# A change to a kernel

A Trainium2 kernel in raw Bass. Each change is traced through the code before it is run; then its result is given, and at the end why.

## The inputs

From the reference program:

~~~python
kernel_name = 'mk_macaron_d1_jaxref_r8_4761d8'
_drawn_inputs = setup_inputs
def setup_inputs(seed: int=0):
    np.random.seed(seed)
    _w = jnp.asarray
    def _L0_attn_setup():
        import jax, jax.numpy as jnp
        import numpy as np
        B, S, D = (2, 256, 256)
        H = 16
        HD = D // H
        key = jax.random.key(seed)
        ks = jax.random.split(key, 6)
        s = 1.0 / np.sqrt(D)
        return {'inputs': jax.random.normal(ks[0], (B, S, D), dtype=jnp.float32), 'w_q': jax.random.normal(ks[1], (D, D), dtype=jnp.float32) * s, 'w_k': jax.random.normal(ks[2], (D, D), dtype=jnp.float32) * s, 'w_v': jax.random.normal(ks[3], (D, D), dtype=jnp.float32) * s, 'w_o': jax.random.normal(ks[4], (D, D), dtype=jnp.float32) * s, 'b_o': jax.random.normal(ks[5], (D,), dtype=jnp.float32) * 0.02}
    _L0_attn_in = _L0_attn_setup()
    def _L0_ffn_setup():
        import jax, jax.numpy as jnp
        import numpy as np
        NUM_EXPERTS = 8
        TOP_K = 2
        key = jax.random.key(seed)
        ks = jax.random.split(key, 5)
        B, L, D, H = (2, 256, 256, 512)
        return {'layer_input': jax.random.normal(ks[0], (B, L, D), jnp.float32), 'router_weight': jax.random.normal(ks[1], (NUM_EXPERTS, D), jnp.float32) * 0.02, 'w_in': jax.random.normal(ks[2], (NUM_EXPERTS, 2 * H, D), jnp.float32) * 0.02, 'w_out': jax.random.normal(ks[3], (NUM_EXPERTS, D, H), jnp.float32) * 0.02, 'bias': jax.random.normal(ks[4], (D,), jnp.float32) * 0.02}
    _L0_ffn_in = _L0_ffn_setup()
    _d = {'L0_attn_inputs': _L0_attn_in['inputs'], 'L0_attn_w_q': _L0_attn_in['w_q'], 'L0_attn_w_k': _L0_attn_in['w_k'], 'L0_attn_w_v': _L0_attn_in['w_v'], 'L0_attn_w_o': _L0_attn_in['w_o'], 'L0_attn_b_o': _L0_attn_in['b_o'], 'L0_ffn_router_weight': _L0_ffn_in['router_weight'], 'L0_ffn_w_in': _L0_ffn_in['w_in'], 'L0_ffn_w_out': _L0_ffn_in['w_out'], 'L0_ffn_bias': _L0_ffn_in['bias']}
    _x0 = _d['L0_attn_inputs']
    _d['L0_attn_inputs'] = jax.random.normal(jax.random.fold_in(jax.random.key(seed), 1), (4, 256, 256), dtype=_x0.dtype)
    del _x0
    return _d
def setup_inputs(seed=0):
    import zlib
    import numpy as np
    out = dict(_drawn_inputs(seed))
    spreads = {}
    factors = {'L0_attn_b_o': 2.732,
     'L0_ffn_router_weight': 3.912,
     'L0_ffn_w_in': 3.387,
     'L0_ffn_w_out': 3.394}
    for name, (base, spread) in spreads.items():
        noise = np.random.default_rng([zlib.crc32(name.encode()), seed]).standard_normal(out[name].shape)
        drawn = base * np.exp(spread * noise) if base else spread * noise
        out[name] = jnp.asarray(drawn.astype(out[name].dtype))
    for name, factor in factors.items():
        out[name] = (out[name] * factor).astype(out[name].dtype)
    return out
~~~

## The kernel

This version passes the check below. Parts that the changes do not touch are left out, as marked.

~~~python
from contextlib import ExitStack
import numpy as np
import concourse.bass as bass
from concourse import mybir
ALU = mybir.AluOpType
ACT = mybir.ActivationFunctionType
F32 = mybir.dt.float32
F16 = mybir.dt.float16
BF16 = mybir.dt.bfloat16
I32 = mybir.dt.int32
U32 = mybir.dt.uint32
F32R = mybir.dt.float32r
AX_X = mybir.AxisListType.X
P = 128
BATCH, SEQ, D = 4, 256, 256
T = BATCH * SEQ
TILES = T // P
DK = D // P
E, TOPK, H = 8, 2, 512
HK = H // P
HEADS, HD = 16, 16
HPC = P // HD
HPAIRS = HEADS // 2
CPAIRS = HPC // 2
SLAG = 2
BLOCKS = (TOPK * T + E * (P - 1)) // P
EVEN, ODD = (BLOCKS + 1) // 2, BLOCKS // 2
LAST = 2
# ... lines 29 to 31 left out
PE_ROWS = (((1, 1), (2, 1), (3, 1), (3, 0)), ((1, 1), (2, 1), (3, 1)))
DVE_ROWS = tuple(tuple((i, k) for i in range(T // P // 2) for k in range(TOPK) if (i, k) not in rows) for rows in PE_ROWS)
PAIRS = TOPK * TILES
NEG = -1.0e30
AHEAD = 4
FULL = TOPK * T // P
PEELED = 7
LOOPED = (BLOCKS - 2 - PEELED) // 2
AFTER = PEELED + 2 * LOOPED
EARLY = 3
CONSTS = 24
IDENT_CONSTS = 3
KSLOTS = 2
P_SCALE = 2.0 ** 15
VBANK = (3, 4, 5, 6, 5, 6, 5, 6)
VALUES = {1: (0, 2), 2: (2, 4), 3: (4, 6), 4: (6, 8)}
THIRDS = {2: (0, 2), 3: (2, 4), 4: (4, 6), 5: (6, 8)}
VSLOTS = 4
GROUPS = (range(0, TILES // 2), range(TILES // 2, TILES - 2), range(TILES - 2, TILES))
LBANK = (3, 7, 2)
# ... lines 52 to 62 left out
TPAIRS = TILES // 2
EPS = 1e-5
def build(nc, x_in, wq_in, wk_in, wv_in, wo_in, bo_in, wr_in, win_in, wout_in, bias_in, out):
    with ExitStack() as ctx:
        def sb(name, shape, dt=F32):
            return ctx.enter_context(nc.sbuf_tensor(name, shape, dt))
        def sem(name):
            return ctx.enter_context(nc.semaphore(name))
        bank = [ctx.enter_context(nc.psum_tensor(f"bank{i}", [P, 512], F32)) for i in range(8)]
        gate_dram = nc.dram_tensor("gate_scratch", (TOPK * T, 1), F32, kind="Internal").ap()
        xn_dram = nc.dram_tensor("xn_scratch", (T, D), F32, kind="Internal").ap()
        y_dram = nc.dram_tensor("y_scratch", (TOPK * T + BLOCKS * P, D), F32, kind="Internal").ap()
        w_hi = sb("w_hi", [P, E, DK, 2 * H], F32R)
        with ExitStack() as room:
            w_raw = room.enter_context(nc.sbuf_tensor("w_raw", [P, E, DK, 2 * H], F32))
        w_lo = sb("w_lo", [P, E, DK, 2 * H], F32R)
        with ExitStack() as room:
            slot_hot = [room.enter_context(nc.sbuf_tensor(f"slot_hot{k}", [P, TILES, P], F32R)) for k in range(LAST)]
        with ExitStack() as room:
# ... lines 82 to 88 stand in the diff
            wq, wk, wv, wo = [room_sb(name, [P, DK, D]) for name in ("wq", "wk", "wv", "wo")]
        w_out = sb("w_out", [P, E, HK, D])
        ctxT = wv
        xT_hi = [sb(f"xT_hi{u}", [P, DK, P], F32R) for u in range(2)]
        xT_lo = [sb(f"xT_lo{u}", [P, DK, P], F32R) for u in range(2)]
        q_hi, q_lo = xT_hi, xT_lo
        with ExitStack() as room:
            pT = [room_sb(f"pT{u}", [P, 2 * 3 * 2, P], F16) for u in range(2)]
# ... lines 97 to 102 stand in the diff
            room_sb("block_place", [P, 2 * 2 * D + 2 * H])
            gT_hi = room_sb("gT_hi", [P, HK, P], F32R)
            gT_lo = room_sb("gT_lo", [P, HK, P], F32R)
            wo_hi = [room_sb(f"wo_hi{u}", [P, HK, D], F32R) for u in range(2)]
            wo_lo = room_sb("wo_lo", [P, HK, D], F32R)
            gated_last = [room_sb(f"gated_last{part}", [P, D], F32R) for part in range(2)]
        with ExitStack() as room:
            gated_before = [room_sb("gated_before0", [P, D], F32R), room_sb("y_place", [P, D]),
                            room_sb("gated_before1", [P, D], F32R)]
        gated_rows = [gated_before[0::2], gated_last]
        arena = sb("arena", [P, 2 * 2 * D + 2 * H + 2 * HK * P + 3 * HK * D + 2 * D])
        def view(base, at, shape, dt=F32, names="abc"):
            words = int(np.prod(shape)) // (1 if dt in (F32, F32R) else 2)
            v = base[:, at:at + words]
            if dt != F32:
                v = v.bitcast(dt)
            if len(shape) > 1:
                dims = names[:len(shape)]
                v = v.rearrange(f"p ({' '.join(dims)}) -> p {' '.join(dims)}", **dict(zip(dims[1:], shape[1:])))
            return v, at + words
        w_out_words = w_out[:, :, :, :].rearrange("p e c d -> p (e c d)")
        xn, at = view(arena, 0, [TILES, D])
        xn_late = view(arena, at, [TILES, D])[0]
        xnT, at = view(arena, at, [DK, T])
        row_hot, at_hot = view(arena, at, [PAIRS, P], F16)
        blk_hot, at_hot = view(arena, at_hot, [PAIRS, BLOCKS + 1], F16)
        blk_pair, at_hot = view(arena, at_hot, [PAIRS, BLOCKS + 1], F16)
        xb, y = [None] * 2, [None] * 2
        at = 0
        for i in range(2):
            xb[i], at = view(arena, at, [D])
            y[i], at = view(arena, at, [D])
        sa, at = view(arena, at, [H])
# ... lines 136 to 142 stand in the diff
        ident = sb("ident", [P, P])
        ident_b = sb("ident_b", [P, P], BF16)
        neg_mask = sb("neg_mask", [P, P], BF16)
        before = sb("before", [P, P], F16)
        ones = sb("ones", [P, P], F16)
# ... lines 148 to 151 left out
        row_nos = sb("row_nos", [P, P], F16)
        blk_nos = sb("blk_nos", [P, BLOCKS + 1], F16)
        pair_id = sb("pair_id", [P, PAIRS, 2], F16)
# ... lines 155 to 157 left out
        x = sb("x", [P, TILES, D])
# ... lines 159 to 163 left out
        best_expert = sb("best_expert", [P, TILES, E], U32)
        choice = sb("choice", [P, TOPK, TILES, E])
        chosen = sb("chosen", [P, TILES, E], F16)
        gap = sb("gap", [P, TILES])
# ... lines 168 to 174 stand in the diff
        slot_token = sb("slot_token", [P, LAST, TILES])
        over_edge = sb("over_edge", [P, E, E])
        n_blocks = sb("n_blocks", [P, E])
        first_block = sb("first_block", [P, E])
        end_block = sb("end_block", [P, E])
        placed = sb("placed", [P, TOPK, TILES, E])
# ... lines 181 to 187 left out
        pair_i = sb("pair_i", [P, BLOCKS], I32)
        empty = sb("empty", [P, BLOCKS])
        scatter_row = sb("scatter_row", [P, BLOCKS], I32)
        gather_row = sb("gather_row", [P, BLOCKS], I32)
# ... lines 192 to 208 left out
        y_loaded = [sem(f"y_loaded{i}") for i in range(TPAIRS)]
# ... lines 210 to 230 left out
        plan_ready = sem("plan_ready")
# ... lines 232 to 260 left out
        v_rest_ready = sem("v_rest_ready")
        v_second_ready = sem("v_second_ready")
        v_ready = sem("v_ready")
# ... lines 264 to 271 left out
        tail_max_done = sem("tail_max_done")
        head_max_done = sem("head_max_done")
        head_probs_ready = sem("head_probs_ready")
        tail_probs_ready = sem("tail_probs_ready")
        high_ready = sem("high_ready")
        low_ready = sem("low_ready")
        pT_ready = [sem(f"pT_ready{u}") for u in range(2)]
        pv_done = sem("pv_done")
        inv_ready = sem("inv_ready")
        ctx_summed = sem("ctx_summed")
        ctx_ready = sem("ctx_ready")
        ctxT_done = sem("ctxT_done")
        ctxT_ready = sem("ctxT_ready")
# ... lines 285 to 287 left out
        block = ctx.enter_context(nc.Block())
        def logits_bank(t):
            return bank[LBANK[[t in tiles for tiles in GROUPS].index(True)]]
        def after_first(f, j, n):
            return f or not isinstance(j, int) or j >= n
        def y_bank(j):
            return 1 if isinstance(j, int) and j == BLOCKS - 1 else 6
# ... lines 295 to 303 stand in the diff
            return range(HPAIRS if new else SUM_STEP)
        def divide(eng, b):
            eng.wait_ge(inv_ready, b)
            eng.wait_ge(ctx_summed, b * 2)
            for qt in range(2):
                ins = eng.tensor_tensor(ctxv[:, qt, :, :], ctxv[:, qt, :, :],
                                        bc(inv_sum[:, qt, :], 2, [P, HEADS, HD]), ALU.mult)
            ins.then_inc(ctx_ready, 1)
        def bc(ap, axis, shape):
            return ap.unsqueeze(axis).to_broadcast(shape)
# ... lines 314 to 321 stand in the diff
                rows = slice(2 * i, 2 * i + 2)
                sp.dma_start(x[:, rows, :], x_rows[:, rows, :]).then_inc(x_loaded[i], 16)
            sp.dma_start(wr[:, :, :], wr_in.rearrange("(k p) e -> p k e", p=P)).then_inc(router_loaded, 16)
            def load_w_out(e):
                sp.dma_start(w_out[:, e, :, :], wout_in[e].rearrange("(k p) n -> p k n", p=P)).then_inc(wout_loaded[e], 16)
            def pass_on_w_out():
                for e in range(E):
                    sp.wait_ge(wout_loaded[e], 32)
                    sp.sem_inc(wout_ready)
            def load_w_in(e):
                sp.dma_start(w_raw[:, e, :, :], win_in[e].rearrange("(k p) n -> p k n", p=P)).then_inc(win_loaded[e], 16)
# ... lines 333 to 337 left out
            for parity in range(2):
                sp.wait_ge(gathered[parity], 16)
            load_w_out(2)
            for e in range(EARLY + 1, E):
                load_w_in(e)
                load_w_out(e - 1)
                sp.wait_ge(win_loaded[e - 1], 16)
            load_w_out(E - 1)
            for dst, src in ((bias_row, bias_in), (bo, bo_in)):
                sp.dma_start(dst[:, :], src.partition_broadcast(P)).then_inc(bias_loaded, 16)
            def turn_parts(g):
                u = g % 2
# ... lines 350 to 356 stand in the diff
                    for g in range(BATCH * HPAIRS):
                        turn_parts(g)
                    sp.wait_ge(logits_done, 2 * len(GROUPS))
                    for e in range(E):
                        if e == E // 2:
                            sp.wait_ge(gathered[0], 16 * (EVEN + 1))
                            sp.wait_ge(gathered[1], 16 * (ODD + 1))
                        load_w_out(e)
                    pass_on_w_out()
                sp.wait_ge(slots_ready, f + 1)
                sp.dma_start(gate_rows, gate[:, :, :]).then_inc(gates_stored, 16)
                sp.wait_ge(rows_zeroed, 16 * LAST * (f + 1))
                sp.wait_ge(scattered[0], 16 * S_EVEN * (f + 1))
# ... lines 370 to 376 stand in the diff
                        sp.dma_start(dst[:, :, :], src.rearrange("(k p) n -> p k n", p=P)).then_inc(attn_w_loaded, 16)
            for i in range(0, TILES, 2):
                sp.wait_ge(x_added, TILES + i + 2)
                sp.dma_start(out_rows[:, i:i + 2, :], x[:, i:i + 2, :]).then_inc(out_stored, 16)
            sp.wait_ge(out_stored, 16 * TPAIRS)
        @block.gpsimd
        def _(pool):
            steps = [0]
            def then(ins):
                steps[0] += 1
                ins.then_inc(const_step, 1)
                pool.wait_ge(const_step, steps[0])
            def iota(t, pattern, base, mult):
                then(pool.iota(t, pattern, base=base, channel_multiplier=mult, allow_small_or_imprecise_dtypes=True))
# ... lines 391 to 404 left out
            iota(block_edge[:, :], [[P, E]], 0, 0)
            then(pool.memset(block_edge[:, 0:1], -1.0))
            then(pool.memset(expert_before[:, :, :], 1.0))
            select(expert_before[:, :, :], [[1, E], [-1, E]], 0, 0, ALU.is_gt, 0.0)
            inverse_root(0, 0)
            iota(block_no[:, :], [[1, BLOCKS]], 0, 0)
            inverse_root(0, 1)
            iota(col[:, :], [[1, P]], 0, 0)
            inverse_root(0, 2)
# ... lines 414 to 420 stand in the diff
            then(pool.memset(neg_mask[:, :], 0.0))
            select(neg_mask[:, :], [[-1, P]], 0, 1, ALU.is_ge, NEG)
            then(pool.tensor_copy(ident_b[:, :], ident[:, :]))
            then(pool.memset(head_mask[:, :], 1.0))
            select(head_mask[:, :], [[-HD, HPC]], 0, 1, ALU.is_ge, 0.0)
            select(head_mask[:, :], [[HD, HPC]], HD - 1, -1, ALU.is_ge, 0.0)
            assert steps[0] == CONSTS
            def add_bias(phase, b, first=0, pairs=TPAIRS):
                pool.wait_ge(xn_ready, TILES * phase + 2 * (first + pairs))
                rows = x[:, 2 * first:2 * (first + pairs), :]
                pool.tensor_tensor(rows, rows, bc(b[:, :], 1, [P, 2 * pairs, D]), ALU.add).then_inc(bias_added, pairs)
# ... lines 432 to 456 left out
            def mark_tokens(f, k, half):
                if half == 0:
                    pool.wait_ge(wo_lo_ready, f * BLOCKS + FULL - 1 + LAST)
                for t in range(half * TILES // 2, (half + 1) * TILES // 2):
                    ins = pool.tensor_scalar(slot_hot[k][:, t, :], col[:, :], slot_token[:, k, t:t + 1], None, ALU.is_equal)
                ins.then_inc(slot_hot_ready, 1)
            def ffn(f):
                pool.wait_ge(plan_ready, f + 1)
                pool.wait_ge(xn_stored, 16 * (f + 1))
                if f:
                    for i in range(TPAIRS):
                        pool.wait_ge(y_loaded[i], 16)
# ... lines 469 to 473 left out
                for j in range(SCATTERED):
# ... lines 475 to 479 left out
                    elif j == SCATTERED // 2 + 2:
                        pool.wait_ge(gates_gathered, 16 * LAST * (f + 1))
                        pool.tensor_tensor(slot_gate[:, :], slot_gate[:, :], live[:, :], ALU.mult).then_inc(slot_gate_ready, 1)
# ... lines 483 to 491 left out
            def mask_keys(b, s):
# ... lines 493 to 497 left out
                for part, (k, ready) in enumerate(((k_hi, k_hi_ready), (k_lo, k_lo_ready))):
                    pool.wait_ge(ready, chunks)
                    for hh in range(2):
                        h = 2 * p + hh
                        ins = pool.tensor_tensor(k_head[s % KSLOTS][:, part, hh, :], k[:, c, :].bitcast(F32),
                                                 head_mask[:, h % HPC:h % HPC + 1].to_broadcast([P, SEQ]), ALU.mult)
                ins.then_inc(k_head_ready, 1)
# ... lines 505 to 517 left out
        def _(act):
            def turn_out(phase, pairs=range(TPAIRS)):
                to = xnT_late if phase == 2 else xnT
                for pair in pairs:
                    act.wait_ge(xnT_in_psum, 4 * phase + pair + 1)
                    act.activation(to[:, :, pair * 256:(pair + 1) * 256],
                                   bank[pair % 2][:, :].rearrange("p (k t) -> p k t", k=DK), ACT.Copy)\
                        .then_inc(xnT_ready, 1)
            def scale_rows(f):
# ... lines 527 to 533 stand in the diff
                act.activation(w_hi[:, e, half, :], w_raw[:, e, half, :], ACT.Copy).then_inc(w_hi_ready, 1)
            def copy_xT(f, j, u):
                act.wait_ge(xT_in_psum, f * BLOCKS + j + 1)
                if after_first(f, j, 2):
                    act.wait_ge(b_done, f * BLOCKS + j - 1)
                act.activation(xT_hi[u][:, :, :], bank[5][:, 0:D].rearrange("p (k t) -> p k t", k=DK), ACT.Copy)\
# ... lines 540 to 561 left out
            def copy_y(f, j, u, scatters_before):
# ... lines 563 to 565 left out
                if isinstance(j, int) and j == 1:
                    act.wait_ge(rows_zeroed, 16 * LAST * (f + 1))
                act.activation(y[u][:, :], bank[6][:, 0:D], ACT.Copy).then_inc(y_copied, 1)
# ... lines 569 to 574 left out
            def ffn(f):
                if f == 0:
                    turn_out(0, range(TPAIRS - 1))
                if f:
                    for n, t in enumerate(GROUPS[2]):
                        act.wait_ge(xnT_in_psum, 4 * 2 + TPAIRS + n)
                        act.activation(xnT_late[:, :, t * P:(t + 1) * P],
                                       bank[1 - n][:, 0:D].rearrange("p (k t) -> p k t", k=DK), ACT.Copy).then_inc(xnT_ready, 1)
# ... lines 583 to 592 left out
                act.activation(e1[:, :], gap[:, :], ACT.Exp).then_inc(e1_ready, 1)
# ... lines 594 to 602 left out
                act.wait_ge(plan_ready, f + 1)
# ... lines 604 to 633 left out
            def chunk(b, c):
                act.wait_ge(qk_done, b * DK + (c + 1))
                reach(act, head_scored, b * HPAIRS + (CPAIRS * (c + 1) - HPAIRS))
                act.activation(k_hi[:, c, :], bank[7][:, SEQ:2 * SEQ], ACT.Copy).then_inc(k_hi_ready, 1)
                act.activation(q_hi[c][:, :, :], bank[7][:, 0:SEQ].rearrange("p (q t) -> p q t", q=2), ACT.Copy,
                               scale=1.0 / SEQ ** 0.5).then_inc(qk_hi_ready, 1)
            def exps(b, s, tail):
# ... lines 641 to 652 left out
                for hh in range(2):
                    h = 2 * p + hh
                    keys = bank[2 + u][:, P * hh:P * (hh + 1)]
                    act.activation(keys, keys, ACT.Exp, bias=neg_max[u][:, 0, hh:hh + 1],
                                   accum_out=row_sum[:, bass.ds(batch, 1), 0, h:h + 1]).then_inc(head_probs_ready, 1)
# ... lines 658 to 669 stand in the diff
                    if old and s == OUT_STEP:
                        act.wait_ge(ctxT_done, b)
                        act.activation(ctxT[:, :, :], bank[7][:, :].rearrange("p (k t) -> p k t", k=DK), ACT.Copy,
                                       scale=1.0 / P_SCALE).then_inc(ctxT_ready, 1)
                    if old if s < SLAG + 1 else new:
                        high(b, s)
                    if old if s < SLAG else new:
                        exps(b, s, True)
                    if not old and s == 0:
# ... lines 679 to 685 left out
                    if s in VALUES and not old:
                        first, last = VALUES[s]
                        for t in range(first, last + 1):
                            if t < last:
                                act.wait_ge(v_done, t + 1)
                                act.activation(v[:, t, :, 0:HD],
                                               bank[VBANK[t]][:, 0:D].rearrange("p (h d) -> p h d", h=HEADS),
                                               ACT.Copy).then_inc(v_first_ready, 1)
                            if s == 1 and t == first:
                                turn_out(1, (3,))
                            if t > first:
                                act.wait_ge(v_rest_ready, t)
                                act.activation(v[:, t - 1, :, HD:2 * HD], v_rest[(t - 1) % VSLOTS][:, :, :], ACT.Copy)\
                                    .then_inc(v_second_ready, 1)
            def finish():
                turn_out(2, (0, 1))
                for qt in range(2):
                    act.wait_ge(ctxT_done, BATCH + qt)
                    act.activation(ctxT[:, :, qt * P:(qt + 1) * P], bank[OBANK[qt]][:, 0:D].rearrange("p (k t) -> p k t", k=DK),
                                   ACT.Copy, scale=1.0 / P_SCALE).then_inc(ctxT_ready, 1)
# ... lines 706 to 711 left out
        def _(dve):
            steps = [0]
            def mark(ins):
                steps[0] += 1
                ins.then_inc(route_step, 1)
                return steps[0]
            def then(ins):
                dve.wait_ge(route_step, mark(ins))
            def measure(phase, i):
                two = slice(2 * i, 2 * i + 2)
# ... lines 722 to 727 left out
                dve.tensor_scalar(var_eps[:, two], mv[:, two, 1], EPS, None, ALU.add).then_inc(var_ready, 1)
            def scale(phase, i):
# ... lines 730 to 740 left out
            def split_low(e):
                for half in range(DK):
                    dve.wait_ge(w_hi_ready, DK * e + half + 1)
                    dve.tensor_tensor(w_lo[:, e, half, :], w_raw[:, e, half, :], w_hi[:, e, half, :].bitcast(F32),
                                      ALU.subtract).then_inc(w_lo_ready, 1)
            def best_of(f, n):
                dve.wait_ge(logits_done, len(GROUPS) * f + n + 1)
                for i in GROUPS[n]:
                    ins = dve.max(best[:, i, :], logits_bank(i)[:, i * E:(i + 1) * E])
                return mark(ins)
            def choose(n, best_at):
                tiles = GROUPS[n]
                dve.wait_ge(route_step, best_at)
                for i in tiles:
                    ins = dve.max_index(best_expert[:, i, :], best[:, i, :], logits_bank(i)[:, i * E:(i + 1) * E])
# ... lines 756 to 761 left out
            def route(f):
# ... lines 763 to 766 left out
                dve.tensor_tensor(gap[:, :], best[:, :, 1], best[:, :, 0], ALU.subtract).then_inc(gap_ready, 1)
# ... lines 768 to 812 left out
                then(one_hot(blk_hot, slice(0, PAIRS), block_twice, blk_nos))
                dve.tensor_tensor(blk_pair[:, :, :].rearrange("p q (n b) -> p q n b", b=2),
                                  blk_hot[:, :, :].rearrange("p q (n b) -> p q n b", b=2),
                                  bc(pair_id[:, :, :], 2, [P, PAIRS, (BLOCKS + 1) // 2, 2]), ALU.mult).then_inc(hot_ready, 1)
# ... lines 817 to 819 left out
                dve.wait_ge(route_step, past_at)
                then(dve.tensor_reduce(block_expert_f[:, :], past[:, :, :], AX_X, ALU.add))
                dve.tensor_scalar(block_expert[:, :], block_expert_f[:, :], float(E - 1), None, ALU.min)
# ... lines 823 to 829 stand in the diff
            def weigh_slots(f):
# ... lines 831 to 838 stand in the diff
                                         bc(tile_edge[:, :], 1, each), ALU.mult, ALU.subtract).then_inc(slots_ready, 1)
            def copy_xT_low(f, j, u):
                dve.wait_ge(xT_hi_ready, f * BLOCKS + j + 1)
                if after_first(f, j, 2):
                    dve.wait_ge(b_done, f * BLOCKS + j - 1)
                dve.tensor_tensor(xT_lo[u][:, :, :], bank[5][:, 0:D].rearrange("p (k t) -> p k t", k=DK),
                                  xT_hi[u][:, :, :].bitcast(F32), ALU.subtract).then_inc(xT_lo_ready, 1)
            def expert(j):
                return dve.value_load(block_expert[0:1, bass.ds(j, 1)], min_val=0, max_val=E - 1)
            def split_out_low(f, j, u, e):
# ... lines 849 to 851 left out
                dve.tensor_tensor(wo_lo[:, :, :], w_out[:, bass.ds(e, 1), :, :].rearrange("p o c d -> p (o c) d"),
                                  wo_hi[u][:, :, :].bitcast(F32), ALU.subtract).then_inc(wo_lo_ready, 1)
            def copy_gT_low(f, j):
                dve.wait_ge(gT_hi_ready, f * BLOCKS + j + 1)
                dve.tensor_tensor(gT_lo[:, :, :], bank[4][:, :].rearrange("p (c t) -> p c t", c=HK),
                                  gT_hi[:, :, :].bitcast(F32), ALU.subtract).then_inc(gT_lo_ready, 1)
            def gated(f, j, u):
# ... lines 859 to 862 left out
                dve.tensor_tensor(g[:, :], sa[:, :], bank[2 + u][:, :], ALU.mult).then_inc(g_done, 1)
            def add_half_bias(f, i):
                dve.wait_ge(bias_loaded, 32)
                dve.wait_ge(xn_ready, TILES * 2 * f + 2 * i + 2)
                two = x[:, 2 * i:2 * i + 2, :]
                dve.scalar_tensor_tensor(two, bc(bias_row[:, :], 1, [P, 2, D]), 0.5, two, ALU.mult, ALU.add)\
                    .then_inc(bias_added, 1)
            def gate_y_low(f, j):
                k = j - SCATTERED
                dve.wait_ge(gated_hi_ready, f * LAST + k + 1)
                dve.scalar_tensor_tensor(gated_rows[k][1][:, :], bank[y_bank(j)][:, 0:D], slot_gate[:, k:k + 1],
                                         gated_rows[k][0][:, :].bitcast(F32), ALU.mult, ALU.subtract).then_inc(gated_lo_ready, 1)
            def add_rows(f, i, k):
                dve.wait_ge(y_loaded[i], 16 * (f + 1))
                n = DVE_ROWS[f].index((i, k))
# ... lines 878 to 884 stand in the diff
                before = [n + 1 for n, (pair, k) in enumerate(DVE_ROWS[f]) if pair == i]
                if before:
                    dve.wait_ge(rows_added, f * len(DVE_ROWS[0]) + max(before))
                dve.wait_ge(spread_done, TPAIRS * f + i + 1)
                two = x[:, 2 * i:2 * i + 2, :].rearrange("p i d -> p (i d)")
                dve.tensor_tensor(two, two, bank[ACC_BANK[i]][:, :], ALU.add).then_inc(x_added, 2)
            def settle_all(f):
                settle(f, 0)
                for i in range(TPAIRS):
# ... lines 894 to 902 left out
                    if f == 0:
                        two = slice(2 * i, 2 * i + 2)
# ... lines 905 to 910 left out
                        dve.tensor_scalar(var_eps[:, two], mv[:, two, 1], EPS, None, ALU.add).then_inc(var_ready, 1)
# ... lines 912 to 958 left out
            def chunk(b, c):
# ... lines 960 to 962 left out
                dve.scalar_tensor_tensor(q_lo[c][:, :, :], bank[7][:, 0:SEQ].rearrange("p (q t) -> p q t", q=2),
                                         1.0 / SEQ ** 0.5, q_hi[c][:, :, :].bitcast(F32),
                                         ALU.mult, ALU.subtract).then_inc(qk_ready, 1)
            def maxima(b, s, tail):
                g = b * HPAIRS + (s - SLAG)
                u = s % 2
                if tail:
                    dve.wait_ge(tail_scored, g + 1)
                    reach(dve, tail_probs_ready, g * 2 - 2)
                    dve.tensor_reduce(neg_max[u][:, 1, :], bank[u][:, :].rearrange("p (h k) -> p h k", h=2),
                                      AX_X, ALU.max, negate=True).then_inc(tail_max_done, 1)
                else:
                    dve.wait_ge(head_scored, g + 1)
                    dve.tensor_reduce(neg_max[u][:, 0, :], bank[2 + u][:, 0:2 * P].rearrange("p (h k) -> p h k", h=2),
                                      AX_X, ALU.max, negate=True).then_inc(head_max_done, 1)
            def low(b, s, tail):
                g = b * HPAIRS + (s - SLAG - 1)
                u = (s - 1) % 2
# ... lines 981 to 988 stand in the diff
                for qt in range(2):
                    dve.tensor_reduce(ctxv[:, qt, :, :], bank[5 + qt][:, :].rearrange("p (h w d) -> p h d w", w=2, d=HD),
                                      AX_X, ALU.add).then_inc(ctx_summed, 1)
# ... lines 992 to 997 left out
            def measure_batch(b):
                dve.wait_ge(attn_added, b + 2)
                for t in (2 * b, 2 * b + 1):
                    ins = dve.bn_stats(stats[:, t, :], x[:, t, :])
                ins.then_inc(stats_done, 1)
            def sum_up(first, pairs):
                dve.wait_ge(stats_done, first + pairs)
                tiles = slice(2 * first, 2 * (first + pairs))
                for t in range(2 * first, 2 * (first + pairs)):
                    ins = dve.bn_aggr(mv[:, t, :], stats[:, t, :])
                then(ins)
                dve.tensor_scalar(var_eps[:, tiles], mv[:, tiles, 1], EPS, None, ALU.add).then_inc(var_ready, pairs)
            def step(b, old, new):
                for s in steps_of(new):
# ... lines 1012 to 1032 left out
                    if s in VALUES and not old:
                        for t in range(*VALUES[s]):
                            dve.wait_ge(v_first_ready, t + 1)
                            reach(dve, v_ready, t + 1 - VSLOTS)
                            dve.tensor_tensor(v_rest[t % VSLOTS][:, :, :],
                                              bank[VBANK[t]][:, 0:D].rearrange("p (h d) -> p h d", h=HEADS),
                                              v[:, t, :, 0:HD], ALU.subtract).then_inc(v_rest_ready, 1)
                    if s in THIRDS and not old:
                        for t in range(*THIRDS[s]):
                            dve.wait_ge(v_second_ready, t + 1)
                            dve.tensor_tensor(v[:, t, :, 2 * HD:3 * HD], v_rest[t % VSLOTS][:, :, :], v[:, t, :, HD:2 * HD],
                                              ALU.subtract).then_inc(v_ready, 1)
# ... lines 1045 to 1050 left out
            def finish():
                dve.wait_ge(pv_done, BATCH * HEADS)
                for qt in range(2):
                    dve.tensor_reduce(ctxv[:, qt, :, :], bank[5 + qt][:, :].rearrange("p (h w d) -> p h d w", w=2, d=HD),
                                      AX_X, ALU.add).then_inc(ctx_summed, 1)
                    if qt == 0:
                        dve.reciprocal(inv_sum[:, :, :], row_sum[:, BATCH - 1, :, :]).then_inc(inv_ready, 1)
                        dve.wait_ge(inv_ready, BATCH)
                    dve.wait_ge(ctx_summed, 2 * (BATCH - 1) + qt + 1)
# ... lines 1060 to 1062 left out
                for qt, t in enumerate(GROUPS[2]):
                    dve.wait_ge(o_done, BATCH + qt)
                    dve.tensor_tensor(x[:, t, :], x[:, t, :], bank[OBANK[qt]][:, 0:D], ALU.add).then_inc(attn_added, 1)
                    dve.wait_ge(attn_added, BATCH + 1 + qt)
                    ins = dve.bn_stats(stats[:, t, :], x[:, t, :])
                ins.then_inc(stats_done, 1)
# ... lines 1069 to 1076 left out
        def _(pe):
# ... lines 1078 to 1080 left out
            def turn(phase, pairs=range(TPAIRS)):
                source = xn_late if phase == 2 else xn
                for pair in pairs:
# ... lines 1084 to 1086 left out
                    for k in range(DK):
                        for i in range(2):
                            at = k * 256 + i * P
# ... lines 1090 to 1092 left out
            def score_experts(f, pairs):
                source = xnT_late if f else xnT
# ... lines 1095 to 1168 left out
            def spread(f, j):
                k = j - SCATTERED
                pe.wait_ge(slot_hot_ready, 2 * (f * LAST + k + 1))
                pe.wait_ge(gated_lo_ready, f * LAST + k + 1)
                last_of = [k == LAST - 1 and all(pair != i for pair, _ in PE_ROWS[f]) for i in range(TPAIRS)]
                for i in range(TPAIRS):
                    for t in (2 * i, 2 * i + 1):
                        for part, rows in enumerate(gated_rows[k]):
                            last = pe.matmul(acc(t), slot_hot[k][:, t, :], rows[:, :], start=(k == 0 and part == 0 and t % 2 == 0),
                                             stop=(last_of[i] and part == 1 and t % 2 == 1), skip_group_check=True)
                    if last_of[i]:
                        last.then_inc(spread_done, 1)
            def acc(t):
                return bank[ACC_BANK[t // 2]][:, t % 2 * D:(t % 2 + 1) * D]
            def add_scaled(f):
                for n, (i, k) in enumerate(PE_ROWS[f]):
# ... lines 1185 to 1191 stand in the diff
            def ffn(f):
                if f == 0:
                    for pair in range(TPAIRS):
                        turn(0, (pair,))
# ... lines 1196 to 1218 left out
                pe.wait_ge(plan_ready, f + 1)
# ... lines 1220 to 1277 left out
            def scores(b, s, tail):
                g = b * HPAIRS + (s - SLAG)
                c, u = (s - SLAG) % HPAIRS // CPAIRS, s % 2
                keys = k_head[s % KSLOTS]
                mask = bc(neg_mask[:, :], 1, [P, 2, P])
                if tail:
                    if (s - SLAG) % CPAIRS == 0:
                        pe.wait_ge(qk_ready, b * DK + (c + 1 - (DK if s < SLAG else 0)))
                    pe.wait_ge(k_head_ready, g + 1)
                    reach(pe, low_ready, g * 2 - 3)
                    to = bank[u][:, :].rearrange("p (h k) -> p h k", h=2)
                else:
                    reach(pe, low_ready, g * 2 - 2)
                    to = bank[2 + u][:, 0:2 * P].rearrange("p (h k) -> p h k", h=2)
                width = SEQ if tail else P
                for n, (q, part) in enumerate(((q_hi[c], 0), (q_hi[c], 1), (q_lo[c], 0))):
                    pe.matmul(to, q[:, 1 if tail else 0, :], keys[:, part, :, 0:width], start=(n == 0), stop=False)
                pe.matmul(to[:, :, width - P:width], ident_b[:, :], mask, start=False, stop=True)\
                    .then_inc(tail_scored if tail else head_scored, 1)
            def weigh(b, s):
# ... lines 1298 to 1304 stand in the diff
                    for i, (qt, kt) in ((4 + hh, (0, 0)), (2 * hh, (1, 0)), (2 * hh + 1, (1, 1))):
                        rows = v[:, bass.ds(b * 2 + (kt - 2 * ago), 1), h, :]
                        to = bank[5 + qt]
                        pe.matmul(to[:, both], turned[:, i, :], rows[:, :, 0:2 * HD], start=(kt == 0), stop=False)
                        pe.matmul(to[:, second], turned[:, i, :], rows[:, :, 2 * HD:3 * HD], start=False, stop=False)
                        last = pe.matmul(to[:, both], turned[:, 6 + i, :], rows[:, :, 0:2 * HD], start=False, stop=(kt == qt))
                    last.then_inc(pv_done, 1)
            def turn_context(b, new):
                pe.wait_ge(ctx_ready, b)
                if new:
# ... lines 1315 to 1327 left out
            def step(b, old, new):
                for s in steps_of(new):
                    if old and s == OUT_STEP + 1:
                        project_out(b)
                    if old if s < SLAG else new:
                        scores(b, s, True)
                    if not new and s >= SLAG:
                        pe.wait_ge(attn_added, BATCH)
                        warm(WARM_END, 7)
                    if not new and s == SUM_STEP - 1:
                        turn(2, (0,))
                    if old and s == OUT_STEP:
# ... lines 1340 to 1349 stand in the diff
                                pe.wait_ge(ctx_summed, b * 2)
                            else:
# ... lines 1352 to 1357 stand in the diff
                    if not old and s == 1:
                        values(0, 1)
                        turn(1, (3,))
                        values(1, 2)
                        pe.wait_ge(xnT_ready, 2 * TPAIRS)
                    elif s in VALUES and not old:
                        values(*VALUES[s])
                if not old:
                    pe.wait_ge(v_ready, TILES)
            def turn_half(qt):
                pe.wait_ge(ctx_ready, BATCH + qt)
# ... lines 1369 to 1372 left out
            def project_half(qt):
                pe.wait_ge(ctxT_ready, BATCH + qt)
# ... lines 1375 to 1378 left out
            def finish():
# ... lines 1380 to 1388 left out
                pe.wait_ge(attn_added, BATCH + 1)
# ... lines 1390 to 1394 left out
def kernel(**inputs):
    import concourse.bacc as bacc
    from concourse.bass_utils import run_bass_kernel_spmd
    def lay(name, turned=False):
# ... lines 1399 to 1413 left out
    ins = [nc.dram_tensor(f"in_{n}", a.shape, F32, kind="ExternalInput").ap() for n, a in arrays.items()]
# ... lines 1415 to 1417 left out
~~~

## The check

Each version is built for the chip and then run in the instruction-level simulator with its race detector on. The run must end, and the outputs must be finite and agree with the reference within bounds. A version can fail by a data race, a semaphore race, a deadlock, NaN or inf, wrong values, a read of memory that it has not written, or a refusal by the build. The simulator fills memory that was never written with NaN and refuses most reads of bytes that still belong to an earlier tile.

## Change 1, to the kernel above

~~~diff
--- before.py
+++ after.py
@@ -82,7 +82,10 @@
             def room_sb(name, shape, dt=F32):
                 return room.enter_context(nc.sbuf_tensor(name, shape, dt))
             v = room_sb("v", [P, TILES, HEADS, 3 * HD], BF16)
-            v_rest = [room_sb(f"v_rest{u}", [P, HEADS, HD]) for u in range(VSLOTS)]
+            with ExitStack() as inner_room:
+                v_rest = [inner_room.enter_context(nc.sbuf_tensor(f"v_rest{u}", [P, HEADS, HD], F32)) for u in range(VSLOTS)]
+            parts_late = room_sb("parts_late", [P, 2, 3 * 2, P], F16)
+            room_sb("rest_place", [P, HEADS, HD])
             with ExitStack() as inner_room:
                 k_head = [inner_room.enter_context(nc.sbuf_tensor(f"k_head{u}", [P, 2, 2, SEQ], F32R)) for u in range(KSLOTS)]
             xnT_late = room_sb("xnT_late", [P, DK, T])
@@ -97,6 +100,7 @@
             ctxv = room_sb("ctxv", [P, 2, HEADS, HD])
             room_sb("xnT_place", [P, DK, T])
             parts = [room_sb(f"parts{u}", [P, 2, 3 * 2, P], F16) for u in range(2)]
+            parts.append(parts_late)
             k_hi = room_sb("k_hi", [P, DK, SEQ], F32R)
             k_lo = room_sb("k_lo", [P, DK, SEQ], F32R)
         with ExitStack() as room:
@@ -136,7 +140,7 @@
         g, at = view(arena, at, [H])
         y_experts = TOPK * TILES // HK
         assert LAST + y_experts <= SCATTERED - FULL + 1 and LAST * TILES * P <= (SCATTERED - LAST * 2 - FULL + 1) * HK * D
-        y_in = view(w_out_words, LAST * HK * D, [TOPK, TILES, D])[0]
+        y_in = view(w_out_words, LAST * HK * D, [TILES, TOPK, D])[0]
         wr = sb("wr", [P, DK, E])
         bias_row = sb("bias_row", [P, D])
         bo = sb("bo", [P, D])
@@ -168,7 +172,7 @@
         e1 = sb("e1", [P, TILES])
         den = sb("den", [P, TILES])
         unread = sb("unread", [P, TILES])
-        gate = sb("gate", [P, TOPK, TILES])
+        gate = sb("gate", [P, TILES, TOPK])
         tile_edge = sb("tile_edge", [P, TILES])
         live = sb("live", [P, LAST])
         slot_gate = sb("slot_gate", [P, LAST])
@@ -295,9 +299,11 @@
         def reach(eng, signal, count):
             if not isinstance(count, int) or count > 0:
                 eng.wait_ge(signal, count)
+        def parts_of(g):
+            return parts[g if g < 2 else (g - 2) % 3]
         def sweep(eng, step):
             step(0, False, True)
-            with eng.Fori(1, BATCH) as b:
+            for b in range(1, BATCH):
                 step(b, True, True)
             step(BATCH, True, False)
         def steps_of(new):
@@ -314,8 +320,8 @@
         x_rows = x_in.rearrange("b (j p) d -> p (b j) d", p=P)
         out_rows = out.rearrange("b (j p) d -> p (b j) d", p=P)
         xn_rows = xn_dram.rearrange("(p i) d -> p i d", p=P)
-        gate_rows = gate_dram.rearrange("(k p i) o -> p k (i o)", p=P, k=TOPK)
-        y_rows = y_dram[0:TOPK * T, :].rearrange("(k p i) d -> p k i d", p=P, k=TOPK)
+        gate_rows = gate_dram.rearrange("(p i k) o -> p i (k o)", p=P, k=TOPK)
+        y_rows = y_dram[0:TOPK * T, :].rearrange("(p i k) d -> p i k d", p=P, k=TOPK)
         @block.sync
         def _(sp):
             for i in range(TPAIRS):
@@ -350,7 +356,7 @@
                 sp.wait_ge(low_ready, g * 2 + 2)
                 if g > 1:
                     sp.wait_ge(pv_done, g * 2 - 2)
-                sp.dma_start(pT[u][:, :, :], parts[u][:, :, :, :].rearrange("p a t k -> p (a t k)"), transpose=True)\
+                sp.dma_start(pT[u][:, :, :], parts_of(g)[:, :, :, :].rearrange("p a t k -> p (a t k)"), transpose=True)\
                     .then_inc(pT_ready[u], 16)
             for f in range(2):
                 if f:
@@ -370,7 +376,7 @@
                 sp.wait_ge(scattered[1], 16 * S_ODD * (f + 1))
                 for i in range(TPAIRS):
                     two = slice(2 * i, 2 * i + 2)
-                    sp.dma_start(y_in[:, :, two, :], y_rows[:, :, two, :]).then_inc(y_loaded[i], 16)
+                    sp.dma_start(y_in[:, two, :, :], y_rows[:, two, :, :]).then_inc(y_loaded[i], 16)
                 if f == 0:
                     sp.wait_ge(wo_lo_ready, BLOCKS)
                     for dst, src in ((wq, wq_in), (wk, wk_in), (wv, wv_in), (wo, wo_in)):
@@ -414,7 +420,7 @@
             iota(tile_edge[:, :], [[1, TILES]], 0, 0)
             then(pool.tensor_scalar(tile_edge[:, :], tile_edge[:, :], 1.0 / TILES, None, ALU.mult))
             inverse_root(0, 3)
-            iota(pair_id[:, :, :].rearrange("p (k i) b -> p k i b", k=TOPK), [[T, TOPK], [1, TILES], [0, 2]], 1, TILES)
+            iota(pair_id[:, :, :].rearrange("p (k i) b -> p k i b", k=TOPK), [[1, TOPK], [TOPK, TILES], [0, 2]], 1, TOPK * TILES)
             iota(row_nos[:, :], [[1, P]], 0, 0)
             iota(blk_nos[:, :], [[1, BLOCKS + 1]], 0, 0)
             iota(trash_id[:, :], [[P, BLOCKS]], TOPK * T + 1, 1)
@@ -527,7 +533,7 @@
                 for i, k in PE_ROWS[f]:
                     act.wait_ge(y_loaded[i], 16 * (f + 1))
                     for t in (2 * i, 2 * i + 1):
-                        ins = act.activation(y_in[:, k, t, :], y_in[:, k, t, :], ACT.Copy, scale=gate[:, k, t:t + 1])
+                        ins = act.activation(y_in[:, t, k, :], y_in[:, t, k, :], ACT.Copy, scale=gate[:, t, k:k + 1])
                     ins.then_inc(y_scaled, 1)
             def split_high(e, half):
                 act.wait_ge(win_loaded[e], 16)
@@ -658,12 +664,16 @@
             def high(b, s):
                 g = b * HPAIRS + (s - SLAG - 1)
                 u = (s - 1) % 2
-                reach(act, pT_ready[u], b * (16 * HPAIRS // 2) + (s - SLAG - 1) // 2 * 16)
+                if g == 4:
+                    act.wait_ge(v_ready, TILES)
+                elif g > 1:
+                    user = g - 2 if g < 4 else g - 3
+                    act.wait_ge(pT_ready[user % 2], user // 2 * 16 + 16)
                 act.wait_ge(tail_probs_ready, g * 2 + 2)
-                act.activation(parts[u][:, 0, 0:4, :], bank[u][:, :].rearrange("p (t k) -> p t k", t=4), ACT.Copy,
+                act.activation(parts_of(g)[:, 0, 0:4, :], bank[u][:, :].rearrange("p (t k) -> p t k", t=4), ACT.Copy,
                                scale=P_SCALE).then_inc(high_ready, 1)
                 act.wait_ge(head_probs_ready, g * 2 + 2)
-                act.activation(parts[u][:, 0, 4:6, :], bank[2 + u][:, 0:2 * P].rearrange("p (t k) -> p t k", t=2), ACT.Copy,
+                act.activation(parts_of(g)[:, 0, 4:6, :], bank[2 + u][:, 0:2 * P].rearrange("p (t k) -> p t k", t=2), ACT.Copy,
                                scale=P_SCALE).then_inc(high_ready, 1)
             def step(b, old, new):
                 for s in steps_of(new):
@@ -823,7 +833,8 @@
                 dve.wait_ge(pairs_done, f + 1)
                 pair_of = bank[7][:, 0:BLOCKS]
                 then(dve.tensor_scalar(pair_i[:, :], pair_of, 1.0, 1.0, ALU.max, ALU.subtract))
-                dve.tensor_scalar(gather_row[:, :], pair_i[:, :], T - 1, None, ALU.bitwise_and).then_inc(plan_ready, 1)
+                dve.tensor_scalar(gather_row[:, :], pair_i[:, :], TOPK.bit_length() - 1, None, ALU.logical_shift_right)\
+                    .then_inc(plan_ready, 1)
                 then(dve.scalar_tensor_tensor(empty[:, :], pair_of, 0.0, trash_id[:, :], ALU.is_equal, ALU.mult))
                 dve.scalar_tensor_tensor(scatter_row[:, :], pair_of, 1.0, empty[:, :], ALU.subtract, ALU.add)\
                     .then_inc(scatter_ready, 1)
@@ -831,8 +842,8 @@
                 dve.wait_ge(e1_ready, f + 1)
                 then(dve.tensor_scalar(den[:, :], e1[:, :], 1.0, None, ALU.add))
                 then(dve.reciprocal(den[:, :], den[:, :]))
-                then(dve.tensor_scalar(gate[:, 0, :], den[:, :], 0.5, None, ALU.mult))
-                then(dve.tensor_tensor(gate[:, 1, :], gate[:, 0, :], e1[:, :], ALU.mult))
+                then(dve.tensor_scalar(gate[:, :, 0], den[:, :], 0.5, None, ALU.mult))
+                then(dve.tensor_tensor(gate[:, :, 1], gate[:, :, 0], e1[:, :], ALU.mult))
                 dve.tensor_scalar(live[:, :], bank[7][:, SCATTERED:BLOCKS], 0.0, None, ALU.is_gt)
                 each = [P, LAST, TILES]
                 dve.scalar_tensor_tensor(slot_token[:, :, :], bc(gather_row[:, SCATTERED:BLOCKS], 2, each), 1.0 / TILES,
@@ -878,7 +889,7 @@
                 if n:
                     dve.wait_ge(rows_added, f * len(DVE_ROWS[0]) + n)
                 for t in (2 * i, 2 * i + 1):
-                    ins = dve.scalar_tensor_tensor(x[:, t, :], y_in[:, k, t, :], gate[:, k, t:t + 1], x[:, t, :],
+                    ins = dve.scalar_tensor_tensor(x[:, t, :], y_in[:, t, k, :], gate[:, t, k:k + 1], x[:, t, :],
                                                    ALU.mult, ALU.add)
                 ins.then_inc(rows_added, 1)
             def settle(f, i):
@@ -981,8 +992,8 @@
                 tiles = slice(0, 4) if tail else slice(4, 6)
                 source = bank[u][:, :] if tail else bank[2 + u][:, 0:2 * P]
                 dve.wait_ge(high_ready, g * 2 + (1 if tail else 2))
-                dve.scalar_tensor_tensor(parts[u][:, 1, tiles, :], source.rearrange("p (t k) -> p t k", k=P), P_SCALE,
-                                         parts[u][:, 0, tiles, :], ALU.mult, ALU.subtract).then_inc(low_ready, 1)
+                dve.scalar_tensor_tensor(parts_of(g)[:, 1, tiles, :], source.rearrange("p (t k) -> p t k", k=P), P_SCALE,
+                                         parts_of(g)[:, 0, tiles, :], ALU.mult, ALU.subtract).then_inc(low_ready, 1)
             def add_up(b):
                 sums = row_sum[:, bass.ds(b - 1, 1), :, :].rearrange("p o q h -> p (o q) h")
                 dve.wait_ge(pv_done, b * HEADS)
@@ -1185,7 +1196,7 @@
                     pe.wait_ge(y_scaled, f * len(PE_ROWS[0]) + n + 1)
                     last_of = all(pair != i for pair, _ in PE_ROWS[f][n + 1:])
                     for t in (2 * i, 2 * i + 1):
-                        last = pe.matmul(acc(t), ident[:, :], y_in[:, k, t, :], start=False, stop=(last_of and t % 2 == 1),
+                        last = pe.matmul(acc(t), ident[:, :], y_in[:, t, k, :], start=False, stop=(last_of and t % 2 == 1),
                                          skip_group_check=True)
                     if last_of:
                         last.then_inc(spread_done, 1)
@@ -1298,7 +1309,7 @@
                 g = b * HPAIRS + (s - SLAG - 3)
                 ago = s < SLAG + 3
                 turned = pT[(s - 1) % 2]
-                pe.wait_ge(pT_ready[(s - 1) % 2], b * (16 * HPAIRS // 2) + ((s - SLAG - 3) // 2 + 1) * 16)
+                pe.wait_ge(pT_ready[g % 2], g // 2 * 16 + 16)
                 for hh in range(2):
                     h = 2 * ((s - SLAG - 3) % HPAIRS) + hh
                     both, second = slice(2 * HD * h, 2 * HD * (h + 1)), slice(2 * HD * h + HD, 2 * HD * (h + 1))
@@ -1340,10 +1351,6 @@
                         turn_context(b, new)
                     if new and s in CHUNK_STEP:
                         chunk(b, CHUNK_STEP.index(s))
-                    if not old and s == SLAG + 1:
-                        pe.wait_ge(v_rest_ready, 1)
-                    if old if s < SLAG else new:
-                        scores(b, s, False)
                     if old if s < SLAG + 3 else new:
                         if s == SLAG + 3:
                             if old:
@@ -1352,6 +1359,10 @@
                                 pe.wait_ge(v_rest_ready, TILES)
                                 pe.wait_ge(v_ready, 2)
                         weigh(b, s)
+                    if not old and s == SLAG + 1:
+                        pe.wait_ge(v_rest_ready, 1)
+                    if old if s < SLAG else new:
+                        scores(b, s, False)
                     if not old and s == 0:
                         turn(1, (1, 2))
                         pe.wait_ge(xnT_ready, TPAIRS + 2)
~~~

### Trace

1. Hunks in order.
 - `v_rest` moves into `inner_room`; `parts_late` and `rest_place` take its place.
 - `parts` gains a third entry.
 - `y_in` becomes [TILES, TOPK, D] and `gate` becomes [P, TILES, TOPK].
 - `parts_of(g)` is added, and `Fori` becomes a Python loop.
 - `gate_rows` and `y_rows` become token-major, and `turn_parts` uses `parts_of(g)`.
 - The `y_in` load slices and the `pair_id` iota change.
 - The ACT scaling indices change.
 - `high` gets new waits.
 - `gather_row` becomes a shift.
 - The gate writes, `add_rows`, `low` and `add_scaled` are reindexed.
 - `weigh` gets a new wait expression.
 - On PE, `weigh` moves ahead of the head `scores`.

2. Space. `v_rest` is 4 slots of 16*16*4 = 1024 B, 4096 B in all. `parts_late` is 2*6*128*2 = 3072 B, plus `rest_place` 1024 B, again 4096 B. The later names `k_head`, `xnT_late` and `wq` therefore keep their addresses. `parts_late` lies over `v_rest` slots 0 to 2.

3. Is `parts_late` written while `v_rest` is live? `parts_of` gives g=0,1 -> 0,1; g=2,3,4 -> 0,1,2; g=5,6,7 -> 0,1,2; g=31 -> (29)%3 = 2. The first late use is g=4, where ACT does `act.wait_ge(v_ready, TILES)`. `v_ready` rises once per tile with the DVE subtraction that is the last reader of `v_rest`, and the ACT reader precedes it through `v_second_ready`. Eight increments cover all slots.
 Can ACT reach this too early and hang? g=4 is s=7 of the first step. The last THIRDS entry is s=5 on DVE, fed by ACT at s=4 and PE `values(6, 8)` at s=4. All lie earlier, so the wait is met.

4. Reuse of parts in `high`.
 - g=2 waits for user 0, `pT_ready[0]` >= 16; g=3 waits for user 1, `pT_ready[1]` >= 16.
 - g=5: user 2, `pT_ready[0]` >= 2//2*16+16 = 32, which is the second DMA on that semaphore (g=0, 2). Right.
 - g=6: user 3, `pT_ready[1]` >= 32. g=7: user 4, `pT_ready[0]` >= 48.
 - g=31: user 28, `pT_ready[0]` >= 240, the 15th even DMA. Right.
 `low` writes half 1 only after `high_ready`, so it inherits the wait.

5. Could two DMAs now share one `pT_ready` in flight? The Trainium skill's DMA page warns that a wait at 16·(k+1) can then pass early. `high(g)` no longer waits for transpose g-2 once g is 4 or more. SP still does `sp.wait_ge(pv_done, g * 2 - 2)`: for g=6 that is 10, meaning `weigh` 0 to 4 done. `weigh` 4 first waits `pT_ready[0]` >= 48, transpose 4 complete. So transpose 6 is issued after transpose 4 has landed. The semaphore stays single-flight, and pT WAR is covered by the same wait. All transposes issue from SP, one stream.

6. `weigh` wait: `g // 2 * 16 + 16`. With b=2, s=7: g=18, 160. The old form: 128 + (2//2+1)*16 = 160. With s=0: g=11, 96; old 128 + (-5//2+1)*16 = 96. `(s-1)%2` equals g%2. Identical.

7. Unrolled `sweep`. `parts_of` and the `if g` tests need Python integers; b is now 0 to 4 and s is Python, so g is an integer everywhere. `bass.ds(b, 1)` already received integers at b=0 and BATCH. In the last step g is 29, 30, 31, and SP's `range(BATCH * HPAIRS)` ends at 31.

8. PE reorder: can `weigh` now block the head scores that its own inputs need? At step s `weigh` takes g=s-5, whose `low` comes at DVE step s-2 from scores of step s-3. SP also needs `weigh` s-7. All are earlier. At s=5 of the first step it waits `v_rest_ready` TILES (DVE s=4) and `v_ready` 2 (DVE s=2), both earlier.
 At s=5 with old it waits `ctx_summed` b*2 before head scores are issued. `add_up(b)` needs `pv_done` b*16, last met at PE s=4. A deadlock would need DVE to place the head maxima of s=5 ahead of `add_up`; the order in lines 1012 to 1032 is left out, so no fault is shown.
 Banks: `weigh` uses 5 and 6, head scores 2 and 3; the waits guarding bank 3 (`v_rest_ready` 1 at s=3, where no `weigh` runs) and banks 5 and 6 moved with their users.

9. Pair numbering. Pair (p,i,k) is now 16p+2i+k; `pair_id` is 1 + k*1 + i*2 + p*16, maximum 2032+14+1+1 = 2048, exact in fp16. `scatter_row` is pair-1 = 16p+2i+k, matching `"(p i k) d -> p i k d"`. `gather_row` is `pair_i` >> 1 (bit_length of 2 is 2, less 1) = 8p+i, the `(p i)` row of `xn_dram`. The shift is an int32-to-int32 bit operation on DVE, like the `bitwise_and` it replaces; the Trainium skill's DVE operand page lists logical shifts as exact in raw-bit mode. `slot_token` still divides token 8p+i by TILES. `gate_dram` row equals pair-1. The gate gather index is left out.

10. Gate and `y_in` operands. `gate[:, t, k:k + 1]` is [P,1]; the gate writes are stride-2 fp32 in SBUF and legal. The DMA shapes [P,8,2] and [P,2,2,256] agree on both sides. ACT, DVE and PE all index `[t, k]`.

11. `y_in` sits in `w_out` from byte 8192 to 24576, and the bytes under it changed meaning. `w_out` overlays `v` (0-12288), `v_rest` (to 16384), `k_head` (to 24576). Now `v` covers pair 0, `v_rest` pair 1, `k_head` slot 0 pair 2, slot 1 pair 3. Before, slot 0 held k=1 of tiles 0-3.
 Pool's part 0 write into slot 0 waits `k_hi_ready` only, and hh=0 lands on tile 4, k=0, which DVE reads in row (2,0). PE and ACT reads precede, because chunk matmuls follow `add_scaled` on PE. For DVE, the order rests on lines left out: the call of `add_rows`, and the Pool's phase-1 `inverse_root`, which takes `var_ready` that DVE raises for later pairs after settling. If those roots precede `mask_keys`, the read is ordered. No printed line opens the race. `v_rest` is written behind DVE's wait on `v_first_ready`, and the low parts behind its wait on `high_ready`.

12. Reload of `w_out` over `parts_late` (expert 3) for f=1: SP first waits `logits_done` 6, downstream of `weigh(31)`, hence of transpose 31 and its writers. The f=0 load of `y_in` over experts 2 to 5 comes under the unchanged assert (2+4 <= 6) and the `scattered` waits.

13. Weighing. The riskiest access with a printed guard is the first write to `parts_late`, closed by `act.wait_ge(v_ready, TILES)`. The remaining doubts are a race of `k_head` slot 0 against DVE row (2,0), then a hang at s=5 over `ctx_summed`; both would need an unfavourable order in lines not printed. The arithmetic, layouts and counts agree, so a pass is expected.

Verdict before the run: it passes the check (chance of passing: 78 in 100).

### Result

The version passed the check. It also gave the right result on a Trainium2 chip.

## Why change 1 passed

A near version failed with a data race:

~~~text
RaceCondition: Single-core race (core 0)
WRITE(w_out) without proper synchronization with prior op READ(k_head1) which is PE instruction #917, but this WRITE is only synchronized with PE instructions through #915.
Prior Instruction I-4911 :  PE Matmult out=[dt.float32@bank1_set:[[512, 128], [1, 512]]] in=[dt.float32r@k_head1_set+512:[[1024, 128], [1, 512]], dt.float32r@xT_hi0_set+128:[[256, 128], [1, 128]]] start_tensor_calc=False stop_tensor_calc=False tile_size=(128, 128) tile_position=(0, 0) 
[cut]
~~~

From that version to this one (the hunks that bear on the fault; 6 others are left out):

~~~diff
--- before.py
+++ after.py
@@ -43,5 +43,4 @@
 IDENT_CONSTS = 3
 KSLOTS = 2
-TURNS = 4
 P_SCALE = 2.0 ** 15
 VBANK = (3, 4, 5, 6, 5, 6, 5, 6)
@@ -84,5 +83,8 @@
                 return room.enter_context(nc.sbuf_tensor(name, shape, dt))
             v = room_sb("v", [P, TILES, HEADS, 3 * HD], BF16)
-            v_rest = [room_sb(f"v_rest{u}", [P, HEADS, HD]) for u in range(VSLOTS)]
+            with ExitStack() as inner_room:
+                v_rest = [inner_room.enter_context(nc.sbuf_tensor(f"v_rest{u}", [P, HEADS, HD], F32)) for u in range(VSLOTS)]
+            parts_late = room_sb("parts_late", [P, 2, 3 * 2, P], F16)
+            room_sb("rest_place", [P, HEADS, HD])
             with ExitStack() as inner_room:
                 k_head = [inner_room.enter_context(nc.sbuf_tensor(f"k_head{u}", [P, 2, 2, SEQ], F32R)) for u in range(KSLOTS)]
@@ -99,4 +101,5 @@
             room_sb("xnT_place", [P, DK, T])
             parts = [room_sb(f"parts{u}", [P, 2, 3 * 2, P], F16) for u in range(2)]
+            parts.append(parts_late)
             k_hi = room_sb("k_hi", [P, DK, SEQ], F32R)
             k_lo = room_sb("k_lo", [P, DK, SEQ], F32R)
@@ -139,10 +142,4 @@
         assert LAST + y_experts <= SCATTERED - FULL + 1 and LAST * TILES * P <= (SCATTERED - LAST * 2 - FULL + 1) * HK * D
         y_in = view(w_out_words, LAST * HK * D, [TILES, TOPK, D])[0]
-        at = E * HK * D - (TURNS - 2) * 2 * 2 * 3 * P
-        for u in range(2, TURNS):
-            more, at = view(w_out_words, at, [2 * 3 * 2, P], F16)
-            pT.append(more)
-            more, at = view(w_out_words, at, [2, 3 * 2, P], F16)
-            parts.append(more)
         wr = sb("wr", [P, DK, E])
         bias_row = sb("bias_row", [P, D])
@@ -303,7 +300,9 @@
             if not isinstance(count, int) or count > 0:
                 eng.wait_ge(signal, count)
+        def parts_of(g):
+            return parts[g if g < 2 else (g - 2) % 3]
         def sweep(eng, step):
             step(0, False, True)
-            with eng.Fori(1, BATCH) as b:
+            for b in range(1, BATCH):
                 step(b, True, True)
             step(BATCH, True, False)
@@ -665,11 +664,15 @@
             def high(b, s):
                 g = b * HPAIRS + (s - SLAG - 1)
-                u, turn = (s - SLAG - 1) % 2, (s - SLAG - 1) % TURNS
-                reach(act, pT_ready[turn], b * (16 * HPAIRS // TURNS) + (s - SLAG - 1) // TURNS * 16)
+                u = (s - 1) % 2
+                if g == 4:
+                    act.wait_ge(v_ready, TILES)
+                elif g > 1:
+                    user = g - 2 if g < 4 else g - 3
+                    act.wait_ge(pT_ready[user % 2], user // 2 * 16 + 16)
                 act.wait_ge(tail_probs_ready, g * 2 + 2)
-                act.activation(parts[turn][:, 0, 0:4, :], bank[u][:, :].rearrange("p (t k) -> p t k", t=4), ACT.Copy,
+                act.activation(parts_of(g)[:, 0, 0:4, :], bank[u][:, :].rearrange("p (t k) -> p t k", t=4), ACT.Copy,
                                scale=P_SCALE).then_inc(high_ready, 1)
                 act.wait_ge(head_probs_ready, g * 2 + 2)
-                act.activation(parts[turn][:, 0, 4:6, :], bank[2 + u][:, 0:2 * P].rearrange("p (t k) -> p t k", t=2), ACT.Copy,
+                act.activation(parts_of(g)[:, 0, 4:6, :], bank[2 + u][:, 0:2 * P].rearrange("p (t k) -> p t k", t=2), ACT.Copy,
                                scale=P_SCALE).then_inc(high_ready, 1)
             def step(b, old, new):
~~~

`w_out` is allocated over `v`, `v_rest` and `k_head`, so a third parts buffer placed in that region must lie on bytes already dead. `parts_late` takes 3072 B, slots 0 to 2 of `v_rest`. Its first writer is ACT in `high` at g=4, behind `act.wait_ge(v_ready, TILES)`. DVE raises `v_ready` in the last subtraction that reads each `v_rest` slot, so eight increments end its life. Later reuse waits on `pT_ready` of the transpose that read the buffer.

The near version cut extra `pT` and `parts` as views of `w_out_words` from `at = E * HK * D - (TURNS - 2) * 2 * 2 * 3 * P`, that is 8192-3072 = 5120 words, byte 20480. `k_head1` lies at bytes 20480 to 24576. There `pT[2]` covers 20480 to 23552 and `parts[2]` covers 23552 to 26624. The message's READ, `k_head1_set+512` into `bank1`, is a tail score's second matmul. The WRITE is through `w_out`; likely one of these two views, though the message does not name its instruction. The printed waits before the `parts` writes in `high` (`pT_ready`, `tail_probs_ready`, `head_probs_ready`) cover earlier transposes and the scores of pair g itself, not a later pair's tail score that reads `k_head1`.

The deciding rule comes from code and message: a write to overlaid bytes must be ordered after their last reader under the other name.

The trace in hindsight. The forecast was right. Step 3 decided it: the first write to `parts_late` comes after all eight `v_ready` increments, with step 4 closing the later reuse (g=31 waits for user 28, 240). Steps 8, 9 and 11 rested on left-out lines: the place of `add_up`, the gate gather's index, and the order of DVE's row (2,0) before Pool's write to `k_head` slot 0. The pass settles all three for the simulator: no hang at `ctx_summed`, right values, no race reported. The chip run gave the right result, which by itself does not prove those orders. Step 11's layout recounts: `y_in` spans bytes 8192 to 24576, pair 2 on slot 0, pair 3 on slot 1.

To carry over. When a change adds a buffer on memory that other names overlay, work out its byte range against every tensor in that room, and find the wait that orders its first writer after the last reader under the old name.
